# A change to a kernel

A Trainium2 kernel in raw Bass. Each change is traced through the code before it is run; then its result is given, and at the end why.

## The inputs

From the reference program:

~~~python
kernel_name = 'mk_adj_preln_d2_adj_r2_9d2d4d'
~~~

The reference program's inputs, by name, type and shape:

~~~text
x: float32 [8192, 128]
adj: float32 [8192, 8192]
L0_gnn_W: float32 [128, 128]
L0_gnn_b: float32 [128]
L1_gnn_w_par: float32 [256]
L1_gnn_b_par: float32 [1]
L1_gnn_w_chi: float32 [256]
L1_gnn_b_chi: float32 [1]
~~~

## The kernel

This version passes the check below. Parts that the changes do not touch are left out, as marked.

~~~python
import concourse.bass as bass
from concourse import mybir
from contextlib import ExitStack
F32 = mybir.dt.float32
F32R = mybir.dt.float32r
U32 = mybir.dt.uint32
ALU = mybir.AluOpType
ACT = mybir.ActivationFunctionType
AX = mybir.AxisListType.X
P = 128
KT = 4
B = P * KT
LN_EPS = 1e-5
ARTANH_MAX = 1.0 - 1e-7
MIN_NORM_SQ = 1e-30
MAX_NORM = 1.0 - 1e-5
SERIES_SQ = 0.0625
RSQRT_SEED = 0x5F3759DF
class Segment:
    def __init__(self, G, n, items, blocks, a_use, turned):
        self.G, self.n, self.items, self.blocks = G, n, items, blocks
        self.prods = [i for i in items if i[3]]
        self.nprod = len(self.prods)
        self.a_use, self.turned = dict(a_use), dict(turned)
def last_of(n, o):
    return min(o, n - 1)
class Panel:
    def __init__(self, phase, G, index):
        self.phase, self.G, self.index = phase, G, index
        self.segments = []
def plan_panels(NB):
    PASS_ORDER = {1: list(range(NB)), 2: [0, 1] + list(range(NB - 1, 1, -1))}
    panels = []
    blocks = index = slot = 0
    a_use = dict.fromkeys(range(4), 0)
    turned = dict.fromkeys(range(4), 0)
    for phase in (1, 2):
        for G in PASS_ORDER[phase]:
            pan = Panel(phase, G, index)
            if phase == 1:
                mixed = min(G, NB - G) // 2
                only_sums = (NB - G - 2 * mixed) // 4
                s0, m0 = NB - 4 * only_sums, G
                todo = [(only_sums, [(s0 + i, 4, False) for i in range(4)]),
                        (mixed, [(0, 2, True), (m0, 2, False), (1, 2, True), (m0 + 1, 2, False)])]
                quads, rest = divmod(G - 2 * mixed, 4)
                todo.append((quads, [(2 * mixed + i, 4, True) for i in range(4)]))
                if rest:
                    todo.append((1, [(G - rest + i, 0, True) for i in range(rest)]
                                 + [(m0 + 2 * mixed + i, 0, False) for i in range(4 - rest)]))
            else:
                quads, rest = divmod(NB - G, 4)
                todo = [(1, [(G + i, 0, True) for i in range(rest)])] if rest else []
                todo.append((min(quads, 1), [(G + rest + i, 0, True) for i in range(4)]))
                todo.append((quads - 1, [(G + rest + 4 + i, 4, True) for i in range(4)]))
            for n, what in todo:
                if n < 1:
                    continue
                items = [((slot + i) % 4, *w) for i, w in enumerate(what)]
                seg = Segment(G, n, items, blocks, a_use, turned)
                pan.segments.append(seg)
                slot += len(items)
                blocks += n * seg.nprod
                for b, _, _, multiplied in items:
                    a_use[b] += n
                    turned[b] += n * multiplied
            pan.multiplies = any(g.nprod for g in pan.segments)
            pan.blocks_end = blocks
            index += pan.multiplies
            panels.append(pan)
    return panels, turned
def gnn_kernel(nc, x, adj, W0, b0, w_par, b_par, w_chi, b_chi, out, x1_dram, t_dram):
    N, D = x.shape
    NB = N // B
    NT = N // P
    assert D == P and NB == 16
    adj_v = adj.rearrange("(g m p) (h c) -> g h p m c", m=KT, p=P, c=B)
    x_v = x.rearrange("(g m p) d -> g p m d", m=KT, p=P)
# ... lines 79 to 81 left out
    panels, turned_all = plan_panels(NB)
    pass1 = [p for p in panels if p.phase == 1]
    pass2 = [p for p in panels if p.phase == 2]
    pairs = [p.G // 2 * 2 for p in pass2[::2]]
    ctx = ExitStack()
    with ctx:
        def sb(name, shape, dt=F32):
            return ctx.enter_context(nc.sbuf_tensor(name, shape, dt))
        def sem(name):
            return ctx.enter_context(nc.semaphore(name))
# ... lines 92 to 106 left out
        WT = sb("WT", [P, P])
# ... lines 108 to 127 left out
        T = ctx.enter_context(nc.psum_tensor("T", [P, 3, 2, B], F32))
        acc = [ctx.enter_context(nc.psum_tensor(f"acc{i}", [P, B], F32)) for i in range(2)]
        TQ = [T[:, k // 2, k % 2, :] for k in range(KT)]
        U = T[:, 2, 0, :]
        V = T[:, 2, 1, :]
# ... lines 133 to 195 left out
        PAIRS = NB // 2
        def each_run(eng, seg, body):
            if seg.n > 1:
                with eng.Fori(0, seg.n) as j:
                    body(j)
            else:
                body(0)
        def positions(G):
            for i in range(NB // 2):
                yield i, (i + 1) % (NB // 2), i % 2, G * (NB // 4) + i // 2, G * 30 + 4 * i
        UNITS_G = 30
        TAIL_UNIT = UNITS_G * NB
        TAIL_USE = NB * (NB // 4)
        @block.sync
        def _(sp):
            def load_x(g):
                sp.dma_start(x_buf[:, g % 2, :].rearrange("p (m d) -> p m d", m=KT), x_v[g]).then_inc(x_loaded[g % 2], 16)
            load_x(0)
            for pan in pass1:
                G = pan.G
                for seg in pan.segments:
                    def run(j):
                        for b, H0, step, multiplied in seg.items:
                            sp.wait_ge(rowsummed_dve[b], seg.a_use[b] + 1 + j)
                            sp.sem_inc(sp_turns, 1)
                            sp.wait_ge(rowsummed_act[b], 2 * seg.a_use[b] + 1 + 2 * j)
                            sp.sem_inc(sp_turns, 1)
                            sp.wait_ge(transposed[b], seg.turned[b] + 1 + (j if multiplied else 0))
                            sp.dma_start(ablk[:, b, :, :], adj_v[G, H0 + step * j]).then_inc(a_loaded[b], 16)
                    each_run(sp, seg, run)
                    if seg is pan.segments[0] and G + 1 < NB:
                        if G >= 1:
                            sp.wait_ge(centred, G)
                        load_x(G + 1)
            for q, pan in enumerate(pass2):
                G = pan.G
                for n, seg in enumerate(pan.segments):
                    def run(j):
                        for b, H0, step, _ in seg.items:
                            if q == n == 0:
                                sp.wait_ge(rowsummed_dve[b], 4 * NB + 1)
                                sp.wait_ge(rowsummed_act[b], 8 * NB + 1)
                            sp.wait_ge(transposed[b], seg.turned[b] + 1 + j)
                            sp.dma_start(ablk[:, b, :, :], adj_v[G, H0 + step * j]).then_inc(a_loaded[b], 16)
                    each_run(sp, seg, run)
                if q % 2:
                    p = q // 2
                    if p:
                        sp.wait_ge(x1_stored, 16 * p)
                        sp.wait_ge(norm_start, p)
                    else:
                        sp.wait_ge(centred, NB)
                    load_x(pairs[p])
                    load_x(pairs[p] + 1)
            for s in range(4):
                sp.wait_ge(transposed[s], turned_all[s] + 1)
            def tile_of(a):
                return a.rearrange("p (m d) -> p m d", m=KT)
            def load_pair(G, H, slot, last_unit):
                sp.wait_ge(turned, last_unit + 6)
                sp.wait_ge(chi_done, last_unit + 6)
                if H is None:
                    sp.dma_start(ablk[:, 2 * slot + 1, :, :], adj_v[G, G]).then_inc(pair_loaded[slot], 32)
                    sp.wait_ge(unit_used, last_unit + 6)
                    sp.dma_start(tile_of(tg[slot][:, 0, :]), t_v[G]).then_inc(pair_t_loaded[slot], 32)
                else:
                    sp.dma_start(ablk[:, 2 * slot + 1, :, :], adj_v[H, G]).then_inc(pair_loaded[slot], 16)
                    sp.dma_start(ablk[:, 2 * slot, :, :], adj_v[G, H]).then_inc(pair_loaded[slot], 16)
# ... lines 264 to 266 left out
            with sp.Fori(0, NB) as G:
                for i, r, slot, _, unit in positions(G):
                    load_pair(G, (G + r) % NB if r else None, slot, unit - (5 if i else 3))
            for g in range(NB // 2):
                load_pair(g, g + NB // 2, g % 2, TAIL_UNIT + 4 * g - (5 if g else 3))
            sp.wait_ge(par_sig, TAIL_UNIT + 2 * NB)
            for g in range(NB):
# ... lines 274 to 279 left out
        def _(pe):
# ... lines 281 to 288 left out
            def u_parts(p):
                pe.wait_ge(z_done, 2 * p + 2)
                if p:
                    pe.wait_ge(sv_read, 7 * p)
                for g, bank in ((pairs[p], U), (pairs[p] + 1, V)):
                    for k in range(KT):
                        c = slice(k * P, (k + 1) * P)
                        mm = nc.tensor.matmul(bank[:, c], outT[:, g * B + k * P:g * B + (k + 1) * P], WT[:, :],
                                              start=True, stop=True)
                    mm.then_inc(u_done, 1)
            def turn_t(p):
                pe.wait_ge(t_ready, p + 1)
                pe.wait_ge(u_read, 2 * p + 2)
                for s, bank in ((0, U), (1, V)):
                    for k in range(KT):
                        c = slice(k * P, (k + 1) * P)
                        mm = nc.tensor.transpose(bank[:, c], t_buf[:, s, c], ident[:, :])
                    mm.then_inc(sv_ready, 1)
            def score_vectors(p, spare):
                tT = [outT[:, g * B:(g + 1) * B] for g in (pairs[p], pairs[p] + 1)]
                pe.wait_ge(sv_read, 7 * p + 2)
                pe.wait_ge(z_done, min(2 * p + 3, NB))
                nc.tensor.matmul(U[:, :], w_left_rep[:, 0, :], tT[0], start=True, stop=True).then_inc(sv_ready, 1)
                nc.tensor.matmul(V[:, :], w_left_rep[:, 0, :], tT[1], start=True, stop=True).then_inc(sv_ready, 1)
                nc.tensor.matmul(spare[:, :], w_left_rep[:, 1, :], tT[0], start=True, stop=True).then_inc(sv_ready, 1)
                pe.wait_ge(sv_read, 7 * p + 3)
                nc.tensor.matmul(U[:, :], w_left_rep[:, 1, :], tT[1], start=True, stop=True).then_inc(sv_ready, 1)
                pe.wait_ge(sv_read, 7 * p + 4)
                for s in range(2):
                    for k in range(KT):
                        c = 2 * (s * KT + k)
                        mm = nc.tensor.matmul(V[:, c:c + 2], tT[s][:, k * P:(k + 1) * P], w_right[:, :],
                                              start=True, stop=True)
                mm.then_inc(sv_ready, 1)
            def turn0(seg, j, t):
                n, k = divmod(t, KT)
                b = seg.prods[n][0]
                if k == 0:
                    pe.wait_ge(a_loaded[b], 16 * (seg.a_use[b] + 1) + 16 * j)
                pe.wait_ge(lo_done, KT * seg.blocks + t + 1 + KT * seg.nprod * j)
                for m in range(KT):
                    mm = nc.tensor.transpose(TQ[k][:, m * P:(m + 1) * P], ablk[:, b, m, k * P:(k + 1) * P], ident[:, :])
                mm.then_inc(turned_tile, 1)
            def multiply0(bank, seg, j, t, start, stop):
                n, k = divmod(t, KT)
                ys = (seg.blocks + n) % 2
# ... lines 335 to 337 left out
                c = slice(k * P, (k + 1) * P)
                mm = nc.tensor.matmul(bank[:, :], y_hi[:, ys, c], at_hi[:, k, :], start=start, stop=False)
                if k == 1:
                    mm.then_inc(transposed[seg.prods[n][0]], 1)
                nc.tensor.matmul(bank[:, :], y_hi[:, ys, c], at_lo[:, k, :], start=False, stop=False)
                nc.tensor.matmul(bank[:, :], y_lo[:, ys, c], at_hi[:, k, :], start=False, stop=stop)\
                    .then_inc(at_used, 1)
            def repetition(bank, seg, j, next_seg, next_j, start=False, stop=False, after_block=None):
                nt = KT * seg.nprod
                for t in range(nt):
                    if t + 2 < nt:
                        turn0(seg, j, t + 2)
                    elif next_seg:
                        turn0(next_seg, next_j, t + 2 - nt)
                    multiply0(bank, seg, j, t, start and t == 0, stop and t == nt - 1)
                    if after_block and t % KT == KT - 1:
                        after_block(t // KT)
            stream0 = [(pan, seg) for pan in panels for seg in pan.segments if seg.nprod]
            turn0(stream0[0][1], 0, 0)
            turn0(stream0[0][1], 0, 1)
            for n, (pan, seg) in enumerate(stream0):
                i, size = pan.index, NB - pan.G
                q = i - (NB - 1)
                bank = acc[i % 2]
                first = n == 0 or stream0[n - 1][0] is not pan
                last = n + 1 == len(stream0) or stream0[n + 1][0] is not pan
                next_seg = stream0[n + 1][1] if n + 1 < len(stream0) else None
                if first:
                    before = 0
                    if i >= 2:
                        if i - 2 < NB - 1:
                            pe.wait_ge(acc_stored, i - 1)
                        else:
                            pe.wait_ge(z_done, i - 2 - (NB - 1) + 1)
                    if pan.phase == 2 and q >= 4:
                        pe.wait_ge(sv_read, 7 * ((q - 4) // 2 + 1))
                def after_block(b):
                    if q >= 2 and q % 2 == 0 and before + b == last_of(size, 1):
                        if q == 2:
                            for s in range(4):
                                pe.wait_ge(rowsummed_act[s], 8 * NB + 1)
                        u_parts(q // 2 - 1)
                    if q >= 3 and q % 2 and before + b == last_of(size, 3):
                        turn_t((q - 3) // 2)
                first_j = 0
                if seg.n > 1:
                    if first:
                        repetition(bank, seg, 0, seg, 1, start=True)
                        first_j = 1
                    if seg.n - 1 > first_j:
                        with pe.Fori(first_j, seg.n - 1) as j:
                            repetition(bank, seg, j, seg, j + 1)
                repetition(bank, seg, seg.n - 1, next_seg, 0, start=first and seg.n == 1, stop=last,
                           after_block=after_block if pan.phase == 2 and seg.n == 1 else None)
                before += seg.nprod * seg.n
                if pan.phase == 2 and q >= 3 and q % 2 and last:
                    score_vectors((q - 3) // 2, acc[(i + 1) % 2])
            u_parts(PAIRS - 1)
            turn_t(PAIRS - 1)
            score_vectors(PAIRS - 1, acc[(i + 1) % 2])
            pe.drain().then_inc(layer0_over, 1)
            pe.wait_ge(layer0_over, 4)
            pe.sem_inc(unit_used, 5)
            outg, outh = acc[0], acc[1]
            def turn(d, slot, blk, half, unit, first_of_use=None):
                if first_of_use is not None:
                    pe.wait_ge(pair_loaded[slot], 32 * first_of_use + 32)
                pe.wait_ge(mixed, unit + 3)
                for k in range(2):
                    for m in range(KT):
                        c = (2 * half + k) * P
                        mm = nc.tensor.transpose(T[:, d % 3, k, m * P:(m + 1) * P], ablk[:, 2 * slot + blk, m, c:c + P],
                                                 ident[:, :])
                mm.then_inc(turned, 1)
            def multiply(d, slot, which, half, unit, bank, start, stop, first_of_use=None):
                if first_of_use is not None:
                    pe.wait_ge(pair_t_loaded[slot], 32 * first_of_use + 32)
                pe.wait_ge(mixed, unit + 6)
                for k in range(2):
                    c = (2 * half + k) * P
                    mm = nc.tensor.matmul(bank[:, :], tg[slot][:, which, c:c + P], mix[:, d % 2, k, :],
                                          start=start and k == 0, stop=stop and k == 1)
                mm.then_inc(unit_used, 1)
            def units_of(d, slot, use, unit0, diagonal):
                if diagonal:
                    for half in range(2):
                        yield d + half, slot, 1, half, use if half == 0 else None, 0, outg, unit0 + half
                else:
                    for v in range(4):
                        o_is_g = v >= 2
                        yield (d + v, slot, 0 if o_is_g else 1, v % 2, use if v == 0 else None,
                               1 if o_is_g else 0, outg if o_is_g else outh, unit0 + v)
            def stream(units, nxt, starts, stops, before):
                for n, (d, slot, blk, half, fu, which, bank, unit) in enumerate(units):
                    if n + 2 < len(units):
                        d2, s2, blk2, half2, fu2, _, _, unit2 = units[n + 2]
                        turn(d2, s2, blk2, half2, unit2, fu2)
                    elif nxt:
                        nxt(n + 2 - len(units))
                    before(n)
                    multiply(d, slot, which, half, unit, bank, starts(n), stops(n), fu)
            turn(0, 0, 1, 0, 0, 0)
            turn(1, 0, 1, 1, 1)
            with pe.Fori(0, NB) as G:
                units = [u for i, r, slot, use, unit0 in positions(G) for u in units_of(4 * i, slot, use, unit0, r == 0)]
                def before(n):
                    if n == 2:
                        pe.wait_ge(outg_added, G + 1)
                    elif n % 4 == 0 and n < 28:
                        pe.wait_ge(outh_added, 7 * G + n // 4 + 1)
                stream(units, lambda v: turn(v, 0, 1, v, UNITS_G * G + UNITS_G + v,
                                             (NB // 4) * G + NB // 4 if v == 0 else None),
                       lambda n: n == 2 or (n % 4 == 0 and n < 28),
                       lambda n: n == UNITS_G - 1 or (n % 4 == 1 and n < 28), before)
            tail = [u for g in range(NB // 2)
                    for u in units_of(4 * g, g % 2, TAIL_USE + g // 2, TAIL_UNIT + 4 * g, False)]
            def before_tail(n):
                g, v = divmod(n, 4)
                if v == 0:
                    pe.wait_ge(outh_added, 7 * NB + g + 1)
                if v == 2:
                    pe.wait_ge(outg_added, NB + g + 1)
# ... lines 460 to 470 left out
        def _(act):
            act.dma_start(W_sb[:, :], W0).then_inc(const_loaded, 16)
            act.dma_start(b_bc[:, :], b0.partition_broadcast(P)).then_inc(const_loaded, 16)
            for c, (w, bb) in enumerate(((w_par, b_par), (w_chi, b_chi))):
                w2 = w.rearrange("(a p o) -> a p o", a=2, o=1)
                act.dma_start(w_left[:, c:c + 1], w2[0]).then_inc(const_loaded, 16)
# ... lines 477 to 484 left out
            def logarithms(p):
                act.wait_ge(ln_in, p + 1)
                nc.scalar.activation(small[:, 21, :], small[:, 20, :], ACT.Ln, bias=1.0, scale=1.0)
                nc.scalar.activation(small[:, 22, :], small[:, 20, :], ACT.Ln, bias=1.0, scale=-1.0).then_inc(ln_out, 1)
            def tT_copies(p):
                for s, bank in ((0, U), (1, V)):
                    act.wait_ge(sv_ready, 7 * p + s + 1)
                    g = pairs[p] + s
                    nc.scalar.copy(outT[:, g * B:(g + 1) * B], bank).then_inc(sv_read, 1)
            def score_copies(p, spare):
                a, b = (slice(g * B, (g + 1) * B) for g in (pairs[p], pairs[p] + 1))
                for n, (to, bank) in enumerate(((left_par_bc[:, a], U), (left_par_bc[:, b], V),
                                                (left_chi_bc[:, a], spare[:, :]), (left_chi_bc[:, b], U))):
                    act.wait_ge(sv_ready, 7 * p + 3 + n)
                    nc.scalar.copy(to, bank).then_inc(sv_read, 1)
                act.wait_ge(sv_ready, 7 * p + 7)
                nc.scalar.copy(right[:, pairs[p] * KT:(pairs[p] + 2) * KT, :],
                               V[:, 0:4 * KT].rearrange("p (k c) -> p k c", c=2)).then_inc(sv_read, 1)
            def acc_copy(pan):
                act.wait_ge(at_used, KT * pan.blocks_end + 5)
                nc.scalar.copy(outT[:, pan.G * B:(pan.G + 1) * B], acc[pan.index % 2][:, :]).then_inc(acc_stored, 1)
            for number, pan in enumerate(panels):
                G, i = pan.G, pan.index
                q = i - (NB - 1)
                if pan.phase == 1 and G >= 2:
                    act.wait_ge(y_done, G - 1)
                before = 0
                for seg in pan.segments:
                    def run(j):
                        prod = 0
                        for n, (b, H0, step, multiplied) in enumerate(seg.items):
                            def high_part(k):
                                h = KT * (seg.blocks + prod) + k + KT * seg.nprod * j
                                act.wait_ge(turned_tile, h + 1)
                                act.wait_ge(at_used, h + 2)
                                nc.scalar.copy(at_hi[:, k, :], TQ[k]).then_inc(hi_done, 1)
                            def row_sum(m):
                                H = H0 + step * j
                                if m == 1:
                                    act.wait_ge(rowsummed_act[b], 2 * seg.a_use[b] + 2 + 2 * j)
                                    act.sem_inc(act_turns, 1)
                                nc.scalar.activation(discard[b], ablk[:, b, m, :], ACT.Copy,
                                                     accum_out=rowparts[:, pan.G % 2, m, bass.ds(H, 1)])\
                                    .then_inc(rowsummed_act[b], 1)
                            if pan.phase == 1:
                                act.wait_ge(a_loaded[b], 16 * (seg.a_use[b] + 1) + 16 * j)
                                act.sem_inc(act_turns, 1)
                            if multiplied:
                                nth = seg.blocks + prod + seg.nprod * j
                                H = H0 + step * j
                                if pan.phase == 1 or pan.G == 0:
                                    act.wait_ge(y_done, H + 1)
                                    act.sem_inc(act_turns, 1)
                                act.wait_ge(at_used, KT * nth + 1)
                                act.sem_inc(act_turns, 1)
                                nc.scalar.copy(y_hi[:, (seg.blocks + prod) % 2, :], y_sb[:, H, :]).then_inc(y_hi_done, 1)
                            for half in range(2):
                                if multiplied:
                                    high_part(2 * half)
                                if pan.phase == 1:
                                    row_sum(half)
                                if multiplied:
                                    high_part(2 * half + 1)
                            prod += multiplied
                            if pan.phase == 2 and seg.n == 1 and q >= 3 and q % 2 and before + n == last_of(NB - G, 3):
                                tT_copies((q - 3) // 2)
                    each_run(act, seg, run)
                    before += seg.n * len(seg.items)
                    if seg is pan.segments[0] and number and panels[number - 1].phase == 1 and panels[number - 1].multiplies:
                        acc_copy(panels[number - 1])
                if pan.phase == 2 and q >= 2:
                    if q % 2:
                        score_copies((q - 3) // 2, acc[(i + 1) % 2])
                    else:
                        logarithms(q // 2 - 1)
            logarithms(PAIRS - 1)
# ... lines 561 to 580 left out
            with act.Fori(0, NB) as G:
                for i, r, slot, use, unit in positions(G):
                    H = (G + r) % NB if r else G
                    d = 4 * i
                    if r:
                        for v in range(2):
                            sigmoids(d + v, H, G, v, unit + v)
                        for v in range(2):
                            sigmoids(d + 2 + v, G, H, v, unit + 2 + v)
                    else:
                        for v in range(2):
                            sigmoids(d + v, G, G, v, unit + v)
# ... lines 593 to 600 left out
                nc.scalar.copy(s_all[:, g, :], T[:, g % 4 // 2, g % 2, :]).then_inc(s_copied, 1)
            act.wait_ge(norm_in, 1)
            nc.scalar.activation(fin[:, 5, :], fin[:, 4, :], ACT.Tanh).then_inc(tanh_out, 1)
        @block.gpsimd
        def _(pool):
            pool.sem_inc(chi_done, 5)
            nc.gpsimd.memset(ident[:, :], 0.0).then_inc(zero_ready, 1)
            pool.wait_ge(zero_ready, 1)
            nc.gpsimd.affine_select(out=ident[:, :], in_=ident[:, :], compare_op=ALU.not_equal, fill=1.0, base=0,
                                    pattern=[[-1, P]], channel_multiplier=1).then_inc(const_ready, 1)
            nc.gpsimd.memset(outT[:, 0:B], 0.0).then_inc(outT_zeroed, 1)
            def centre(g):
                s = g % 2
                pool.wait_ge(mean_ready, g + 1)
                if g >= 2:
                    pool.wait_ge(y_done, g - 1)
                x3 = x_buf[:, s, :].rearrange("p (m d) -> p m d", m=KT)
                c3 = cen_buf[:, s, :].rearrange("p (m d) -> p m d", m=KT)
                nc.gpsimd.tensor_tensor(c3, x3, small[:, s, 0:KT].unsqueeze(2).to_broadcast([P, KT, P]), ALU.subtract)\
                    .then_inc(pool_step, 1)
                pool_steps[0] += 1
                pool.wait_ge(pool_step, pool_steps[0])
                nc.gpsimd.tensor_tensor(sq_buf[:, s, :], cen_buf[:, s, :], cen_buf[:, s, :], ALU.mult).then_inc(centred, 1)
            def y_parts(pan, seg):
                def run(j):
                    for n, (_, H0, step, _) in enumerate(seg.prods):
                        ys = (seg.blocks + n) % 2
                        H = H0 + step * j
                        nth = seg.blocks + n + seg.nprod * j
                        pool.wait_ge(y_hi_done, nth + 1)
                        pool.sem_inc(pool_turns, 1)
                        nc.gpsimd.tensor_tensor(y_lo[:, ys, :], y_sb[:, H, :], y_hi[:, ys, :].bitcast(F32), ALU.subtract)\
                            .then_inc(y_split, 1)
                if seg.nprod:
                    each_run(pool, seg, run)
            centre(0)
            for pan in pass1:
                G = pan.G
                for seg in pan.segments:
                    y_parts(pan, seg)
                if G + 1 < NB:
                    centre(G + 1)
            def pair_rows(v, p):
                return v[pairs[p]:pairs[p] + 2].rearrange("g p m d -> p g m d")
            def buf_rows(buf):
                return buf[:, :, :].rearrange("p g (m d) -> p g m d", m=KT)
            def store_x1(p):
                pool.wait_ge(x1_ready, p + 1)
                pool.dma_start(pair_rows(x1_v, p), buf_rows(x_buf)).then_inc(x1_stored, 16)
            def store_t(p):
                pool.wait_ge(t_ready, p + 1)
                pool.dma_start(pair_rows(t_v, p), buf_rows(t_buf)).then_inc(t_stored, 16)
            def clear(p):
                pool.wait_ge(sv_ready, 7 * p + 7)
                nc.gpsimd.memset(outT[:, pairs[p] * B:(pairs[p] + 2) * B], 0.0).then_inc(outT_zeroed, 1)
            def add_bias(p):
                for s in range(2):
                    pool.wait_ge(x_loaded[s], 16 * (NB // 2 + p + 1))
                    x3 = x_buf[:, s, :].rearrange("p (m d) -> p m d", m=KT)
                    nc.gpsimd.tensor_tensor(x3, x3, b_bc[:, :].unsqueeze(1).to_broadcast([P, KT, P]), ALU.add)\
                        .then_inc(xb_ready, 1)
            for q, pan in enumerate(pass2):
                for n, seg in enumerate(pan.segments):
                    y_parts(pan, seg)
                    if n == 0 and q >= 2 and q % 2 == 0:
                        add_bias(q // 2 - 1)
                        if q >= 4:
                            clear(q // 2 - 2)
                if q >= 2:
                    if q % 2:
                        store_t((q - 3) // 2)
                    else:
                        store_x1(q // 2 - 1)
            add_bias(PAIRS - 1)
            clear(PAIRS - 2)
            store_x1(PAIRS - 1)
            store_t(PAIRS - 1)
            clear(PAIRS - 1)
            pool.wait_ge(x1_stored, 16 * PAIRS)
            pool.wait_ge(t_stored, 16 * PAIRS)
            pool.drain().then_inc(layer0_over, 1)
            pool.wait_ge(layer0_over, 4)
            def times_adj(d, slot, blk, half, unit, use=None):
                if use is not None:
                    pool.wait_ge(pair_loaded[slot], 32 * use + 32)
                pool.wait_ge(chi_sig, unit + 1)
                i = nc.gpsimd.tensor_tensor(chi[:, d % 5, :, :], chi[:, d % 5, :, :],
                                            ablk[:, 2 * slot + blk, 2 * half:2 * half + 2, :], ALU.mult)
                i.then_inc(chi_done, 1)
            with pool.Fori(0, NB) as G:
                for i, r, slot, use, unit in positions(G):
                    if r:
                        for v in range(4):
                            times_adj(4 * i + v, slot, v // 2, v % 2, unit + v, use if v == 0 else None)
                    else:
                        for v in range(2):
                            times_adj(4 * i + v, slot, 1, v, unit + v, use if v == 0 else None)
            for g in range(NB // 2):
                for v in range(4):
                    times_adj(4 * g + v, g % 2, v // 2, v % 2, TAIL_UNIT + 4 * g + v,
                              TAIL_USE + g // 2 if v == 0 else None)
            sq4 = shared[:, 0:N].rearrange("p (g c) -> p g c", c=B)
            pool.wait_ge(outg_added, NB + NB // 2 + 1)
# ... lines 704 to 707 left out
        def _(dve):
            steps = [0]
            def step(i):
                steps[0] += 1
                i.then_inc(dve_step, 1)
                dve.wait_ge(dve_step, steps[0])
            def rsqrt_seed(r, w, a, sh):
                step(nc.vector.tensor_scalar(a[sh].bitcast(U32), w[sh].bitcast(U32), 1, None, ALU.logical_shift_right))
                step(nc.vector.tensor_scalar(r[sh].bitcast(U32), a[sh].bitcast(U32), -1.0, float(RSQRT_SEED), ALU.mult, ALU.add))
            def newton(r, w, a, sh):
                step(nc.vector.tensor_tensor(a[sh], r[sh], r[sh], ALU.mult))
                step(nc.vector.scalar_tensor_tensor(out=a[sh], in0=a[sh], scalar=-0.5, in1=w[sh], op0=ALU.mult, op1=ALU.mult))
                step(nc.vector.scalar_tensor_tensor(out=r[sh], in0=a[sh], scalar=1.5, in1=r[sh], op0=ALU.add, op1=ALU.mult))
            def rows(a):
                return a.rearrange("p (m d) -> p m d", m=KT)
            def wide(a):
                return a.unsqueeze(2).to_broadcast([P, KT, P])
            for s in range(4):
                dve.sem_inc(rowsummed_dve[s], 1)
# ... lines 727 to 734 left out
            def mean_of(g):
                s = g % 2
                dve.wait_ge(x_loaded[s], 16 * (g // 2 + 1))
                if g >= 2:
                    dve.wait_ge(centred, g - 1)
                if g:
                    dve.wait_ge(mean_ready, g)
                step(nc.vector.reduce_sum(small[:, 2, 0:KT], rows(x_buf[:, s, :]), AX))
                nc.vector.tensor_scalar(small[:, s, 0:KT], small[:, 2, 0:KT], 1.0 / D, None, ALU.mult).then_inc(mean_ready, 1)
            def low_parts(seg, n, j, half):
                for k in (2 * half, 2 * half + 1):
                    h = KT * (seg.blocks + n) + k + KT * seg.nprod * j
                    dve.wait_ge(hi_done, h + 1)
                    nc.vector.tensor_tensor(at_lo[:, k, :], TQ[k], at_hi[:, k, :].bitcast(F32), ALU.subtract)\
                        .then_inc(lo_done, 1)
# ... lines 750 to 753 left out
            def y_sums(g):
                for s in range(4):
                    dve.wait_ge(rowsummed_dve[s], 4 * (g + 1) + 1)
                    dve.wait_ge(rowsummed_act[s], 8 * (g + 1) + 1)
                step(nc.vector.reduce_sum(w1[:, hi], rowparts[:, g % 2, :, :], AX))
                dve.wait_ge(centred, g + 1)
                step(nc.vector.reduce_sum(w1[:, lo], rows(sq_buf[:, g % 2, :]), AX))
            def y_variance(g):
                step(nc.vector.tensor_scalar(filled[:, hi], w1[:, hi], 0.0, None, ALU.is_gt))
                step(nc.vector.tensor_scalar(w1[:, lo], w1[:, lo], 1.0 / D, LN_EPS, ALU.mult, ALU.add))
                step(nc.vector.tensor_scalar(w1[:, hi], w1[:, hi], MIN_NORM_SQ, None, ALU.max))
            def y_seed(g):
                rsqrt_seed(r1, w1, a1, both)
            def y_newton(g):
                newton(r1, w1, a1, both)
            def y_scale(g):
                step(nc.vector.tensor_tensor(dinv[:, g * KT:(g + 1) * KT], r1[:, hi], filled[:, hi], ALU.mult))
                step(nc.vector.tensor_tensor(a1[:, lo], r1[:, lo], dinv[:, g * KT:(g + 1) * KT], ALU.mult))
            def y_rows(g):
                nc.vector.scalar_tensor_tensor(out=rows(y_sb[:, g, :]), in0=rows(cen_buf[:, g % 2, :]), scalar=0.0,
                                               in1=wide(a1[:, lo]), op0=ALU.max, op1=ALU.mult).then_inc(y_done, 1)
            Y_STAGES = (y_sums, y_variance, y_seed, y_newton, y_newton, y_newton, y_scale, y_rows)
            mean_of(0)
            for pan in pass1:
                G = pan.G
                for seg in pan.segments:
                    def run(j, stages=()):
                        prod = 0
                        for n, (b, H0, step_H, multiplied) in enumerate(seg.items):
                            def row_sum(m):
                                H = H0 + step_H * j
                                if m == 2:
                                    dve.wait_ge(a_loaded[b], 16 * (seg.a_use[b] + 1) + 16 * j)
                                i = nc.vector.reduce_sum(rowparts[:, pan.G % 2, m, bass.ds(H, 1)], ablk[:, b, m, :], AX)
                                if m == 3:
                                    i.then_inc(rowsummed_dve[b], 1)
                            for half in range(2):
                                if multiplied:
                                    low_parts(seg, prod, j, half)
                                row_sum(2 + half)
                                if stages:
                                    stages[2 * n + half](G - 1)
                            prod += multiplied
                    if seg is pan.segments[0] and G:
                        run(0, Y_STAGES)
                        if seg.n > 1:
                            with dve.Fori(1, seg.n) as j:
                                run(j)
                    else:
                        each_run(dve, seg, run)
                if G + 1 < NB:
                    mean_of(G + 1)
            def pair(a):
                return a[:, :, :].rearrange("p s (m d) -> p (s m) d", m=KT)
            def pair_wide(a):
                return a.unsqueeze(2).to_broadcast([P, 2 * KT, P])
            sm, mean, var, w, r, a = (small[:, n, :] for n in (7, 8, 9, 10, 11, 12))
            n2, rn, norm = (small[:, n, :] for n in (13, 14, 15))
            f, x2, poly, near0 = (small[:, n, :] for n in (16, 17, 18, 19))
            al = (slice(None), slice(None))
            def add_passes(q):
                g, i = pass2[q].G, pass2[q].index
                dve.wait_ge(at_used, KT * pass2[q].blocks_end + 5)
                if g:
                    dve.wait_ge(acc_stored, g)
                else:
                    dve.wait_ge(outT_zeroed, 1)
                o = outT[:, g * B:(g + 1) * B]
                nc.vector.tensor_tensor(o, acc[i % 2][:, :], o, ALU.add).then_inc(z_done, 1)
            def scale_rows(p):
                for s, bank in ((0, U), (1, V)):
                    g = pairs[p] + s
                    dve.wait_ge(u_done, 2 * p + s + 1)
                    nc.vector.tensor_tensor(rows(hsq_buf[:, s, :]), rows(bank), wide(dinv[:, g * KT:(g + 1) * KT]), ALU.mult)\
                        .then_inc(u_read, 1)
            def add_x(p):
                dve.wait_ge(u_read, 2 * p + 2)
                dve.wait_ge(xb_ready, 2 * p + 2)
                nc.vector.tensor_tensor(x_buf[:, :, :], hsq_buf[:, :, :], x_buf[:, :, :], ALU.add).then_inc(x1_ready, 1)
            def mean_rows(p):
                dve.wait_ge(x1_ready, p + 1)
                step(nc.vector.reduce_sum(sm, pair(x_buf), AX))
                step(nc.vector.tensor_scalar(mean, sm, 1.0 / D, None, ALU.mult))
            def centre_rows(p):
                nc.vector.tensor_tensor(pair(h_buf), pair(x_buf), pair_wide(mean), ALU.subtract).then_inc(norm_start, 1)
                dve.wait_ge(norm_start, p + 1)
            def square_rows(p):
                step(nc.vector.tensor_tensor(hsq_buf[:, :, :], h_buf[:, :, :], h_buf[:, :, :], ALU.mult))
            def variance(p):
                step(nc.vector.reduce_sum(var, pair(hsq_buf), AX))
                step(nc.vector.tensor_scalar(w, var, 1.0 / D, LN_EPS, ALU.mult, ALU.add))
            def variance_seed(p):
                rsqrt_seed(r, w, a, al)
            def variance_newton(p):
                newton(r, w, a, al)
            def normalise(p):
                step(nc.vector.scalar_tensor_tensor(out=pair(h_buf), in0=pair(h_buf), scalar=0.0, in1=pair_wide(r),
                                                    op0=ALU.max, op1=ALU.mult))
            def norm_squared(p):
                step(nc.vector.reduce_sum(n2, pair(hsq_buf), AX))
                step(nc.vector.tensor_scalar(n2, n2, MIN_NORM_SQ, None, ALU.max))
            def norm_seed(p):
                rsqrt_seed(rn, n2, a, al)
            def norm_newton(p):
                newton(rn, n2, a, al)
            def norm_clipped(p):
                step(nc.vector.tensor_tensor(norm, n2, rn, ALU.mult))
                nc.vector.tensor_scalar(small[:, 20, :], norm, ARTANH_MAX, None, ALU.min).then_inc(ln_in, 1)
            ROW_STAGES = (scale_rows, add_x, mean_rows, centre_rows, square_rows, variance,
                          variance_seed, variance_newton, variance_newton, variance_newton, normalise,
                          square_rows, norm_squared, norm_seed, norm_newton, norm_newton, norm_newton, norm_clipped)
            def half_log_ratio(p):
                dve.wait_ge(ln_out, p + 1)
                step(nc.vector.tensor_tensor(f, small[:, 21, :], small[:, 22, :], ALU.subtract))
                step(nc.vector.scalar_tensor_tensor(out=f, in0=f, scalar=0.5, in1=rn, op0=ALU.mult, op1=ALU.mult))
            def series_start(p):
                step(nc.vector.tensor_scalar(near0, n2, SERIES_SQ, None, ALU.is_lt))
                step(nc.vector.tensor_scalar(x2, n2, SERIES_SQ, None, ALU.min))
                step(nc.vector.tensor_scalar(poly, x2, 1.0 / 13, None, ALU.mult))
            def series(p):
                for o in (11, 9, 7, 5, 3):
                    step(nc.vector.scalar_tensor_tensor(out=poly, in0=poly, scalar=1.0 / o, in1=x2, op0=ALU.add, op1=ALU.mult))
            def series_or_logs(p):
                step(nc.vector.scalar_tensor_tensor(out=poly, in0=poly, scalar=1.0, in1=f, op0=ALU.add, op1=ALU.subtract))
                step(nc.vector.tensor_tensor(poly, poly, near0, ALU.mult))
                step(nc.vector.tensor_tensor(f, f, poly, ALU.add))
            def tangent(p):
                if p:
                    dve.wait_ge(t_stored, 16 * p)
                    dve.wait_ge(sv_ready, 7 * (p - 1) + 2)
                else:
                    for s in range(4):
                        dve.wait_ge(rowsummed_act[s], 8 * NB + 1)
                nc.vector.tensor_tensor(pair(t_buf), pair(h_buf), pair_wide(f), ALU.mult).then_inc(t_ready, 1)
                dve.wait_ge(t_ready, p + 1)
            TANGENT_STAGES = (half_log_ratio, series_start, series, series_or_logs, tangent)
            for q, pan in enumerate(pass2):
                size = NB - pan.G
                if q == 0:
                    stages, of, halves = Y_STAGES, NB - 1, 8
                elif q == 1:
                    stages, of, halves = (), 0, 1
                elif q % 2 == 0:
                    stages, of, halves = ROW_STAGES, q // 2 - 1, 2 * size
                else:
                    stages, of, halves = TANGENT_STAGES, (q - 3) // 2, 2 * (last_of(size, 3) + 1)
                done = half_blocks = 0
                for seg in pan.segments:
                    for j in range(seg.n):
                        for b in range(seg.nprod):
                            for half in range(2):
                                low_parts(seg, b, j, half)
                                half_blocks += 1
                                if half_blocks == 2 and q:
                                    add_passes(q - 1)
                                if stages is ROW_STAGES and half_blocks < 2 * last_of(size, 1) + 2:
                                    continue
                                if done < len(stages):
                                    due = -(-(len(stages) - done) // (halves - half_blocks + 1))
                                    for stage in stages[done:done + due]:
                                        stage(of)
                                    done += due
            add_passes(NB - 1)
            for stage in ROW_STAGES + TANGENT_STAGES:
                stage(PAIRS - 1)
            dve.wait_ge(sv_read, 7 * PAIRS)
            for c in range(2):
                step(nc.vector.tensor_scalar(right[:, :, c], right[:, :, c], bias2[:, c:c + 1], None, ALU.add))
            dve.wait_ge(outT_zeroed, PAIRS + 1)
            dve.drain().then_inc(layer0_over, 1)
            dve.wait_ge(layer0_over, 4)
            def par(d, unit):
                dve.wait_ge(turned, unit + 6)
                dve.wait_ge(par_sig, unit + 1)
                nc.vector.tensor_tensor(T[:, d % 3, :, :], T[:, d % 3, :, :], sig_par[:, d % 3, :, :], ALU.mult).then_inc(par_done, 1)
            def add_chi(d, unit):
                dve.wait_ge(par_done, unit + 4)
                dve.wait_ge(chi_done, unit + 6)
                dve.wait_ge(unit_used, unit + 4)
                nc.vector.tensor_tensor(mix[:, d % 2, :, :], T[:, d % 3, :, :], chi[:, d % 5, :, :], ALU.add).then_inc(mixed, 1)
            def add_out(block_no, bank, done, used, h_before, g_before):
                dve.wait_ge(unit_used, used + 6)
                dve.wait_ge(outh_added, h_before + 1)
                dve.wait_ge(outg_added, g_before + 1)
                o = outT[:, bass.ts(block_no, B)]
                nc.vector.tensor_tensor(o, bank[:, :], o, ALU.add).then_inc(done, 1)
            outg, outh = acc[0], acc[1]
            par(0, 0)
# ... lines 942 to 944 left out
            with dve.Fori(0, NB) as G:
                unit0 = UNITS_G * G
                for d in range(2, UNITS_G + 2):
# ... lines 948 to 950 left out
                    par((d + 1) % UNITS_G, unit0 + d + 1)
                    if d % 4 == 3 and d < 28:
                        r = d // 4 + 1
                        add_out((G + r) % NB, outh, outh_added, unit0 + d - 2, 7 * G + r - 1, G)
# ... lines 955 to 985 left out
_INS = ['x', 'adj', 'L0_gnn_W', 'L0_gnn_b', 'L1_gnn_w_par', 'L1_gnn_b_par', 'L1_gnn_w_chi', 'L1_gnn_b_chi']
def kernel(**inputs):
# ... lines 988 to 993 left out
    for name in _INS:
        a = _np.ascontiguousarray(inputs[name])
        arrays[f"in_{name}"] = a
        args.append(nc.dram_tensor(f"in_{name}", a.shape, _mybir.dt.from_np(a.dtype), kind="ExternalInput").ap())
    shape = arrays["in_x"].shape
    out = nc.dram_tensor("out_dram", shape, _mybir.dt.float32, kind="ExternalOutput").ap()
    x1 = nc.dram_tensor("x1_dram", shape, _mybir.dt.float32, kind="Internal").ap()
    t = nc.dram_tensor("t_dram", shape, _mybir.dt.float32, kind="Internal").ap()
    gnn_kernel(nc, *args, out, x1, t)
    r = _run(nc, [arrays], core_ids=[0])
    return r.results[0]["out_dram"]
~~~

## The check

Each version is built for the chip and then run in the instruction-level simulator with its race detector on. The run must end, and the outputs must be finite and agree with the reference within bounds. A version can fail by a data race, a semaphore race, a deadlock, NaN or inf, wrong values, a read of memory that it has not written, or a refusal by the build. The simulator fills memory that was never written with NaN and refuses most reads of bytes that still belong to an earlier tile.

## Change 1, to the kernel above

~~~diff
--- before.py
+++ after.py
@@ -24,12 +24,14 @@
         self.a_use, self.turned = dict(a_use), dict(turned)
 def last_of(n, o):
     return min(o, n - 1)
+def u_after(n):
+    return 0 if n <= 4 else 1
 class Panel:
     def __init__(self, phase, G, index):
         self.phase, self.G, self.index = phase, G, index
         self.segments = []
 def plan_panels(NB):
-    PASS_ORDER = {1: list(range(NB)), 2: [0, 1] + list(range(NB - 1, 1, -1))}
+    PASS_ORDER = {1: list(range(NB)), 2: [14, 15, 0, 1, 12, 13, 10, 11, 8, 9, 6, 7, 4, 5, 2, 3]}
     panels = []
     blocks = index = slot = 0
     a_use = dict.fromkeys(range(4), 0)
@@ -227,12 +229,14 @@
                         if G >= 1:
                             sp.wait_ge(centred, G)
                         load_x(G + 1)
+            first_use = set(range(4))
             for q, pan in enumerate(pass2):
                 G = pan.G
-                for n, seg in enumerate(pan.segments):
+                for seg in pan.segments:
                     def run(j):
                         for b, H0, step, _ in seg.items:
-                            if q == n == 0:
+                            if b in first_use:
+                                first_use.remove(b)
                                 sp.wait_ge(rowsummed_dve[b], 4 * NB + 1)
                                 sp.wait_ge(rowsummed_act[b], 8 * NB + 1)
                             sp.wait_ge(transposed[b], seg.turned[b] + 1 + j)
@@ -372,13 +376,14 @@
                     if pan.phase == 2 and q >= 4:
                         pe.wait_ge(sv_read, 7 * ((q - 4) // 2 + 1))
                 def after_block(b):
-                    if q >= 2 and q % 2 == 0 and before + b == last_of(size, 1):
+                    if q >= 2 and q % 2 == 0 and before + b == u_after(size):
                         if q == 2:
                             for s in range(4):
                                 pe.wait_ge(rowsummed_act[s], 8 * NB + 1)
                         u_parts(q // 2 - 1)
                     if q >= 3 and q % 2 and before + b == last_of(size, 3):
                         turn_t((q - 3) // 2)
+                pause = last and next_seg and stream0[n + 1][0].segments[0] is not next_seg
                 first_j = 0
                 if seg.n > 1:
                     if first:
@@ -387,9 +392,12 @@
                     if seg.n - 1 > first_j:
                         with pe.Fori(first_j, seg.n - 1) as j:
                             repetition(bank, seg, j, seg, j + 1)
-                repetition(bank, seg, seg.n - 1, next_seg, 0, start=first and seg.n == 1, stop=last,
+                repetition(bank, seg, seg.n - 1, None if pause else next_seg, 0, start=first and seg.n == 1, stop=last,
                            after_block=after_block if pan.phase == 2 and seg.n == 1 else None)
                 before += seg.nprod * seg.n
+                if pause:
+                    turn0(next_seg, 0, 0)
+                    turn0(next_seg, 0, 1)
                 if pan.phase == 2 and q >= 3 and q % 2 and last:
                     score_vectors((q - 3) // 2, acc[(i + 1) % 2])
             u_parts(PAIRS - 1)
@@ -532,7 +540,7 @@
                             if multiplied:
                                 nth = seg.blocks + prod + seg.nprod * j
                                 H = H0 + step * j
-                                if pan.phase == 1 or pan.G == 0:
+                                if pan.phase == 1 or q == 0:
                                     act.wait_ge(y_done, H + 1)
                                     act.sem_inc(act_turns, 1)
                                 act.wait_ge(at_used, KT * nth + 1)
@@ -890,7 +898,7 @@
             for q, pan in enumerate(pass2):
                 size = NB - pan.G
                 if q == 0:
-                    stages, of, halves = Y_STAGES, NB - 1, 8
+                    stages, of, halves = Y_STAGES, NB - 1, 2
                 elif q == 1:
                     stages, of, halves = (), 0, 1
                 elif q % 2 == 0:
@@ -906,7 +914,7 @@
                                 half_blocks += 1
                                 if half_blocks == 2 and q:
                                     add_passes(q - 1)
-                                if stages is ROW_STAGES and half_blocks < 2 * last_of(size, 1) + 2:
+                                if stages is ROW_STAGES and half_blocks < 2 * u_after(size) + 2:
                                     continue
                                 if done < len(stages):
                                     due = -(-(len(stages) - done) // (halves - half_blocks + 1))
~~~

### Trace

1. The hunks, in order.
 - `u_after(n)`: 0 for n <= 4, else 1. `PASS_ORDER[2]` becomes 14, 15, 0, 1, 12, 13, 10, 11, 8, 9, 6, 7, 4, 5, 2, 3. This alters `pairs`, slots, block numbers and segments of phase 2.
 - SP: the `rowsummed_*` waits now go with each slot's first phase 2 use (`first_use`), on `ablk`.
 - PE: `u_parts` comes after block `u_after(size)` (banks U, V). `pause` moves the two look-ahead `turn0` calls behind the last multiply of a panel.
 - ACT: the `y_done` wait is for `q == 0`.
 - DVE: `Y_STAGES` are spread over 2 half blocks. The start of `ROW_STAGES` follows `u_after`.

2. Plan. Every phase 1 segment has four items, so phase 2 starts at slot 0.
 - q=0 (G=14) has one segment of 2 blocks in slots 0, 1. q=1 (G=15) has 1 block in slot 2.
 - q=2 (G=0) has rest 0: a segment of 4 blocks in slots 3, 0, 1, 2, then n=3 repetitions of 4. q=3 (G=1) starts with rest 3.
 - q=4 (G=12) has `NB - G` = 4, `divmod(4, 4)` = (1, 0): a single segment of 4 blocks, n=1.
 - q=6 (G=10) starts with rest 2; q=8 (G=8) starts with 4 blocks.
 - `pairs` = 14, 0, 12, 10, 8, 6, 4, 2, each pair covered by its two panels.

3. Does SP overwrite a block that still has its row sum to come? Slots 0, 1 are first used at q=0, slot 2 at q=1, slot 3 at q=2, each in an n=1 segment, so the Python set is consumed outside any `Fori`. The waits ask 4·16+1 = 65 and 8·16+1 = 129, the totals of 64 blocks per slot plus one. Each first load is covered.

4. Is y of block 15 ready? In q=0 the second item has H=15, and ACT waits `y_done` >= 16. DVE runs 8 stages over 2 halves: due = 4 at half 1 and 4 at half 2, so `y_rows(15)` is issued after block 0's low parts, which need only y of 14. `y_sums(15)` asks for phase 1 sums only. Later panels come behind ACT's wait. No cycle and no stale read arises here.

5. Does `pause` lose or reorder a tile? With `next_seg` None, t = nt-2 and nt-1 only multiply; then `turn0(next_seg, 0, 0)` and `(…, 1)` issue. The `turned_tile` count is unchanged. The last multiplies wait on less than before, and `transposed` at k == 1 still follows the turn of k = 3. In phase 2 each panel's first segment has products, so pause never applies there.

6. Accumulator banks. q=2 has i=17 and waits `z_done` >= 1, from `add_passes(0)` in q=1. q=1 (i=16) waits `acc_stored` >= 15; ACT makes that copy after q=0's segment. For G=0, `outT_zeroed` >= 1 comes from the opening memset; `clear(0)` only comes in q=4, behind `sv_ready` 7. These close.

7. Now the row stages. `add_x(p)` on DVE has `dve.wait_ge(xb_ready, 2 * p + 2)`. The increments come from Pool's `add_bias(p)`, which stands after `y_parts(pan, seg)` for n == 0, that is, after all blocks of the panel's first segment. How far must DVE be for Pool to get past a four-block segment?
 - Pool's last block, 3, waits `y_hi_done`. ACT issues that copy after `high_part(3)` of block 2.
 - That waits for the turn of tile 4·2+3 = 11, which PE issues at t = 9, after `multiply0` of t = 8.
 - That multiply reads `at_lo[:, 0, :]` of block 2, written by DVE's `low_parts` at half block 5. The waits in `multiply0` are left out, but the operand is printed.
 So DVE must have done half block 5 before it waits in `add_x`. VectorE's queue is strict FIFO, as the Trainium skill's page "TensorE: Matmul & The Clock Gate" states, so a later `low_parts` cannot pass a blocked wait.

8. q=2, size 16, `u_after` 1: stages start at half block 4, due = ceil(18/29) = 1, `scale_rows`. PE's `u_parts(0)` follows block 1, with `z_done` 2 from `add_passes(1)` at half 2. At half 5 the low parts come first, then `add_x`. Step 7 is met exactly; q=2 gets through.

9. q=4, size 4, `u_after(4)` = 0, `halves` = 8, p = 1.
 - Half 1: low parts of block 0, tiles 0, 1; `1 < 2`, continue.
 - Half 2: tiles 2, 3, `add_passes(3)` (`z_done` 4); then `2 < 2` is false, and due = ceil(18/(8-2+1)) = ceil(18/7) = 3: `scale_rows`, `add_x`, `mean_rows`.
 - `scale_rows(1)` waits `u_done` 3 and 4. PE finishes block 0, having turned tiles 4 and 5, and issues `u_parts(1)` with `z_done` 4 and `sv_read` 7, both reached. It passes.
 - `add_x(1)` waits `xb_ready` >= 4, while `add_bias(0)` gave 2.

10. Can Pool supply it at that moment? Pool needs y_hi of blocks 0 to 3. ACT copies block 1's y_hi, then high parts of tiles 4 and 5. PE turns tile 6 at t = 4 and comes to `multiply0` of t = 4, whose low part is written at DVE's half 3, not issued. Tile 7 is never turned, so ACT never gets past block 1's `high_part(3)` and never copies block 2's y_hi. Pool stays at block 2 of `y_parts`, and `add_bias(1)` is not reached. The cycle is DVE `xb_ready`, Pool `y_hi_done`, ACT `turned_tile`, PE's multiply, DVE `low_parts`.

11. Might a spare credit open it? `xb_ready` is raised in the printed code only by `add_bias`, and `add_x(0)` asks for 2, exactly its two increments. Some setup lines are left out, but an initial credit of 2 would void the wait. The old order never had this case: its even panels from q=2 had G = 15, 13, …, 3, first segments of 1 or 3 blocks. At size 3 the stages began at half 4, where Pool needs only DVE's half 3.

12. Remaining places. q=8, size 8, would also stop: at half 4, due = ceil(18/13) = 2 includes `add_x` before half 5. Size 6 starts with two blocks and is free of it. SP's x load for p=1 at the end of q=3 waits `x1_stored` 16 and `norm_start` 1, both supplied by q=2's stages, so it causes no earlier stop.

13. Weighing. No unordered access was found up to q=4. The wait cycle there is fixed by program order on every schedule, with no dependence on timing. The forecast is a hang in panel G=12 with DVE at `add_x(1)`.

Verdict before the run: it deadlocks (chance of passing: 4 in 100).

### Result

The version deadlocked.

~~~text
DeadlockException: Deadlock detected!
simulate(): machine quiescent with 28 timeline(s) still parked — deadlock:
  core 0 I-18038: parked on SemWait { wait: SyncWait { sync_type: semaphore, id: 116, ant_name: Some("turned_tile"), wait_mode: sem_ge_imm, wait_value: Some(624), wait_reg: None }, receive_overhead_ns: 4 }
  core 0 I-1924: parked on SemWait { wait: SyncWait { sync_type: semaphore, id: 115, ant_name: Some("transposed3"), wait_mode: sem_ge_imm, wait_value: Some(22), wait_reg: None }, receive_overhead_ns: 0 }
  core 0 I-21825: parked on SemWait { wait: SyncWait { sync_type: semaphore, id: 120, ant_name: Some("y_hi_done"), wait_mode: sem_ge_imm, wait_value: Some(157), wait_reg: None }, receive_overhead_ns: 8 }
  core 0 I-26158: parked on SemWait { wait: SyncWait { sync_type: semaphore, id: 139, ant_name: Some("xb_ready"), wait_mode: sem_ge_imm, wait_value: Some(4), wait_reg: None }, receive_overhead_ns: 7 }
  core 0 I-8454: parked on SemWait { wait: SyncWait { sync_type: semaphore, id: 118, ant_name: Some("lo_done"), wait_mode: sem_ge_imm, wait_value: Some(625), wait_reg: None }, receive_overhead_ns: 29 }
[cut]
~~~

## Trying a fix

Step 10 found this cycle. The parked waits match: DVE `xb_ready` 4, Pool `y_hi_done` 157, ACT `turned_tile` 624, PE likely `lo_done` 625. A repair must run `add_bias` before the panel's first `y_parts`; that also covers step 12's q=8 and keeps `u_after`.

~~~diff
--- before.py
+++ after.py
@@ -669,10 +669,10 @@
                         .then_inc(xb_ready, 1)
             for q, pan in enumerate(pass2):
+                if q >= 2 and q % 2 == 0:
+                    add_bias(q // 2 - 1)
                 for n, seg in enumerate(pan.segments):
                     y_parts(pan, seg)
-                    if n == 0 and q >= 2 and q % 2 == 0:
-                        add_bias(q // 2 - 1)
-                        if q >= 4:
-                            clear(q // 2 - 2)
+                    if n == 0 and q >= 4 and q % 2 == 0:
+                        clear(q // 2 - 2)
                 if q >= 2:
                     if q % 2:
~~~

`add_bias(p)` now needs only `x_loaded`. SP issues those loads at the end of the preceding odd panel, behind `x1_stored` and `norm_start` counts that earlier panels supply, so no block of the new panel is required. The loads still follow the last readers of `x_buf`, and counts stay unchanged. Panels after G=12 have never run, and left-out waits or aliases could hide a second fault; a pass is nevertheless likely. Chance of passing: 85 in 100.

The patched version passed the check.

The pass confirms the repair: `add_bias(p)` no longer stands behind blocks that need a blocked DVE, at q=4 and q=8 alike. It cures the fault and keeps the whole change, though the first blocks' `y_parts` now queue behind the x load, an overlap given up. For p=0 the forecast's "behind `x1_stored` and `norm_start` counts" is false: that load waits `centred` NB. The forecast's "must" is too strict. Pool was parked at `y_hi_done` 157, which is block 2's, so at q=4 an `add_bias` after block 1 would also be reached, and holding `add_x` until after half block 5 would open the cycle too (neither was run). The patched version was not run on a chip.

## Why change 1 failed

The rule is that an engine blocked in a wait must not owe, later in its own program, what the awaited engine needs first. It comes from the code's program order. In the earlier order the even panels from q=2 had odd sizes and first segments of 1 or 3 blocks, which kept `add_bias` clear of it. The Trainium skill's page "TensorE: Matmul & The Clock Gate" gives VectorE, ScalarE and GpSimdE strict FIFO queues and keeps TensorE's matmuls in program order, so a chip would hang too (not run).

The trace in hindsight. Steps 9 and 10 decided it. Step 4 is false in "asks for phase 1 sums only": `y_sums(15)` also waits for `centred` 16, which `centre(15)` supplies in pass 1. Step 12 is false in "both supplied by q=2's stages": `norm_start` 1 is, but `x1_stored` 16 comes from Pool's `store_x1(0)`. Neither touches the finding. The result settles step 11's doubt about an initial credit: `xb_ready` 4 was not met. Step 12's second stop at q=8 recounts correctly but was not reached; the patched version does not have it, since `add_bias` there precedes the panel's first `y_parts`. Step 7 inferred the wait in `multiply0` from its operand, since its lines are left out. The message bears it out: with 154 blocks before q=4, a wait of `turn0` for `lo_done` 625 would be tile 8's, which comes after the turn of tile 7, and ACT still waits for that turn at `turned_tile` 624.

To carry over. When work is reordered or a wait is moved earlier, recount what the producing engine must finish before its increment, and compare what that needs from the waiting engine with what the waiting engine has issued where it blocks. Here that means blocks of the first segment against half blocks, for each panel size.
